# Moving the high-part rounding of the context copy and of the GELU output from GpSimd to ScalarE, with the semaphores re-counted

A Trainium2 kernel in raw Bass, reviewed for correctness before it was run.

## The reference

~~~python
import numpy as np
import jax
import jax.numpy as jnp
def _softmax(x, axis=-1):
    return jax.nn.softmax(x, axis=axis)
def _gelu(x):
    return jax.nn.gelu(x, approximate=True)
def _silu(x):
    return jax.nn.silu(x)
def _sigmoid(x):
    return jax.nn.sigmoid(x)
def _layernorm(x, axis=-1, eps=1e-05):
    m = jnp.mean(x, axis=axis, keepdims=True)
    v = jnp.var(x, axis=axis, keepdims=True)
    return (x - m) / jnp.sqrt(v + eps)
def _scatter_add(tgt, idx, src, axis=0):
    return tgt.at[idx].add(src)
def _segment_sum(src, seg, n):
    return jax.ops.segment_sum(src, seg, n)
kernel_name = 'mk_xattn_seq_d2_seqx_r8_d2d27d'
def setup_inputs(seed: int=0):
    np.random.seed(seed)
    _w = jnp.asarray
    def _rec_inputs():
        import jax
        import jax.numpy as jnp
        _rk = jax.random.key(seed)
        x = 7.22e-05 + 1 * jax.random.normal(jax.random.fold_in(_rk, 1), (4, 256, 256), jnp.float32)
        _lenS = 256 - jax.random.randint(jax.random.fold_in(_rk, 7), (4,), 0, max(1, 256 // 4) + 1, jnp.int32)
        _lenS2 = 512 - jax.random.randint(jax.random.fold_in(_rk, 8), (4,), 0, max(1, 512 // 4) + 1, jnp.int32)
        _ctx_2048P = jax.random.normal(jax.random.fold_in(_rk, 11), (4, 16, 256), jnp.float32)
        _ctx_2048c = jax.random.dirichlet(jax.random.fold_in(_rk, 511), 0.3 * jnp.ones((16,), jnp.float32), (4, 512))
        _ctx_2048t = jnp.einsum('bsk,bkd->bsd', _ctx_2048c, _ctx_2048P)
        _ctx_2048t = _ctx_2048t * jax.lax.rsqrt(jnp.mean(jnp.square(_ctx_2048t)) + 1e-12) * 0.953939
        ctx_2048 = 2.81802e-05 + 1.00001 * (_ctx_2048t + 0.3 * jax.random.normal(jax.random.fold_in(_rk, 611), (4, 512, 256), jnp.float32))
        _validS = jnp.arange(256)[None, :] < _lenS[:, None]
        _validS2 = jnp.arange(512)[None, :] < _lenS2[:, None]
        _causal = jnp.tril(jnp.ones((256, 256), dtype=bool))
        mask_BxS2_bf1 = jnp.ones((4, 512), dtype=bool)
        return (x, ctx_2048, mask_BxS2_bf1)
    x, ctx_2048, mask_BxS2_bf1 = _rec_inputs()
    def _L0_xattn_setup():
        import jax, jax.numpy as jnp
        import numpy as np
        D = 256
        H = 16
        HD = D // H
        INNER = 4 * D
        EPS = 1e-05
        def layer_norm(x, w, b):
            mu = jnp.mean(x, axis=-1, keepdims=True)
            var = jnp.mean(jnp.square(x - mu), axis=-1, keepdims=True)
            return (x - mu) * jax.lax.rsqrt(var + EPS) * w + b
        key = jax.random.key(seed)
        ks = jax.random.split(key, 12)
        B, LQ, LK = (4, 128, 256)
        std = 0.02
        inp = {'hidden_states': jax.random.normal(ks[0], (B, LQ, D), jnp.float32), 'encoder_hidden_states': jax.random.normal(ks[1], (B, LK, D), jnp.float32), 'encoder_attention_mask': jnp.ones((B, LK), dtype=bool), 'ln1_w': jnp.ones((D,), jnp.float32), 'ln1_b': jnp.zeros((D,), jnp.float32), 'q_w': jax.random.normal(ks[2], (D, D), jnp.float32) * std, 'q_b': jnp.zeros((D,), jnp.float32), 'k_w': jax.random.normal(ks[3], (D, D), jnp.float32) * std, 'k_b': jnp.zeros((D,), jnp.float32), 'v_w': jax.random.normal(ks[4], (D, D), jnp.float32) * std, 'v_b': jnp.zeros((D,), jnp.float32), 'cproj_w': jax.random.normal(ks[5], (D, D), jnp.float32) * std, 'cproj_b': jnp.zeros((D,), jnp.float32), 'ln2_w': jnp.ones((D,), jnp.float32), 'ln2_b': jnp.zeros((D,), jnp.float32), 'fc_w': jax.random.normal(ks[6], (D, INNER), jnp.float32) * std, 'fc_b': jnp.zeros((INNER,), jnp.float32), 'proj_w': jax.random.normal(ks[7], (INNER, D), jnp.float32) * std, 'proj_b': jnp.zeros((D,), jnp.float32)}
        return inp
    _L0_xattn_all = _L0_xattn_setup()
    _L0_xattn_in = {k: v for k, v in _L0_xattn_all.items() if k in ('ln1_w', 'ln1_b', 'q_w', 'q_b', 'k_w', 'k_b', 'v_w', 'v_b', 'cproj_w', 'cproj_b', 'ln2_w', 'ln2_b', 'fc_w', 'fc_b', 'proj_w', 'proj_b')}
    del _L0_xattn_all
    def _L1_xattn_setup():
        import jax, jax.numpy as jnp
        import numpy as np
        H = 256
        B, L, S = (4, 512, 10)
        key = jax.random.key(seed)
        k1, k2, k3, k4, k5, k6 = jax.random.split(key, 6)
        scale = 1.0 / np.sqrt(H)
        return {'h_english': jax.random.normal(k1, (B, L, H), dtype=jnp.float32), 'h_lojban': jax.random.normal(k2, (B, S, H), dtype=jnp.float32), 'w_q': jax.random.normal(k3, (H, H), dtype=jnp.float32) * scale, 'w_k': jax.random.normal(k4, (H, H), dtype=jnp.float32) * scale, 'w_v': jax.random.normal(k5, (H, H), dtype=jnp.float32) * scale, 'w_o': jax.random.normal(k6, (H, H), dtype=jnp.float32) * scale, 'alpha': jnp.float32(0.1)}
    _L1_xattn_all = _L1_xattn_setup()
    _L1_xattn_in = {k: v for k, v in _L1_xattn_all.items() if k in ('w_q', 'w_k', 'w_v', 'w_o', 'alpha')}
    del _L1_xattn_all
    return {'x': x, 'ctx_2048': ctx_2048, 'mask_BxS2_bf1': mask_BxS2_bf1, 'L0_xattn_ln1_w': _L0_xattn_in['ln1_w'], 'L0_xattn_ln1_b': _L0_xattn_in['ln1_b'], 'L0_xattn_q_w': _L0_xattn_in['q_w'], 'L0_xattn_q_b': _L0_xattn_in['q_b'], 'L0_xattn_k_w': _L0_xattn_in['k_w'], 'L0_xattn_k_b': _L0_xattn_in['k_b'], 'L0_xattn_v_w': _L0_xattn_in['v_w'], 'L0_xattn_v_b': _L0_xattn_in['v_b'], 'L0_xattn_cproj_w': _L0_xattn_in['cproj_w'], 'L0_xattn_cproj_b': _L0_xattn_in['cproj_b'], 'L0_xattn_ln2_w': _L0_xattn_in['ln2_w'], 'L0_xattn_ln2_b': _L0_xattn_in['ln2_b'], 'L0_xattn_fc_w': _L0_xattn_in['fc_w'], 'L0_xattn_fc_b': _L0_xattn_in['fc_b'], 'L0_xattn_proj_w': _L0_xattn_in['proj_w'], 'L0_xattn_proj_b': _L0_xattn_in['proj_b'], 'L1_xattn_w_q': _L1_xattn_in['w_q'], 'L1_xattn_w_k': _L1_xattn_in['w_k'], 'L1_xattn_w_v': _L1_xattn_in['w_v'], 'L1_xattn_w_o': _L1_xattn_in['w_o'], 'L1_xattn_alpha': _L1_xattn_in['alpha']}
def reference(x, ctx_2048, mask_BxS2_bf1, L0_xattn_ln1_w, L0_xattn_ln1_b, L0_xattn_q_w, L0_xattn_q_b, L0_xattn_k_w, L0_xattn_k_b, L0_xattn_v_w, L0_xattn_v_b, L0_xattn_cproj_w, L0_xattn_cproj_b, L0_xattn_ln2_w, L0_xattn_ln2_b, L0_xattn_fc_w, L0_xattn_fc_b, L0_xattn_proj_w, L0_xattn_proj_b, L1_xattn_w_q, L1_xattn_w_k, L1_xattn_w_v, L1_xattn_w_o, L1_xattn_alpha):
    import jax
    import jax.numpy as jnp
    def _L0_xattn_ref(hidden_states, encoder_hidden_states, encoder_attention_mask, ln1_w, ln1_b, q_w, q_b, k_w, k_b, v_w, v_b, cproj_w, cproj_b, ln2_w, ln2_b, fc_w, fc_b, proj_w, proj_b):
        import jax, jax.numpy as jnp
        import numpy as np
        D = 256
        H = 16
        HD = D // H
        INNER = 4 * D
        EPS = 1e-05
        def layer_norm(x, w, b):
            mu = jnp.mean(x, axis=-1, keepdims=True)
            var = jnp.mean(jnp.square(x - mu), axis=-1, keepdims=True)
            return (x - mu) * jax.lax.rsqrt(var + EPS) * w + b
        B, LQ, _ = hidden_states.shape
        LK = encoder_hidden_states.shape[1]
        residual = hidden_states
        x = layer_norm(hidden_states, ln1_w, ln1_b)
        q = (x @ q_w + q_b).reshape(B, LQ, H, HD).transpose(0, 2, 1, 3)
        k = (encoder_hidden_states @ k_w + k_b).reshape(B, LK, H, HD).transpose(0, 2, 1, 3)
        v = (encoder_hidden_states @ v_w + v_b).reshape(B, LK, H, HD).transpose(0, 2, 1, 3)
        scale = 1.0 / np.sqrt(HD).astype(np.float32)
        scores = jnp.einsum('bhqd,bhkd->bhqk', q, k) * scale
        mask = encoder_attention_mask[:, None, None, :]
        mask_value = jnp.finfo(scores.dtype).min
        scores = jnp.where(mask, scores, mask_value)
        attn = jax.nn.softmax(scores, axis=-1)
        out = jnp.einsum('bhqk,bhkd->bhqd', attn, v)
        out = out.transpose(0, 2, 1, 3).reshape(B, LQ, D)
        out = out @ cproj_w + cproj_b
        hidden = out + residual
        residual = hidden
        y = layer_norm(hidden, ln2_w, ln2_b)
        y = jax.nn.gelu(y @ fc_w + fc_b, approximate=True)
        y = y @ proj_w + proj_b
        return residual + y
    def _L1_xattn_ref(h_english, h_lojban, w_q, w_k, w_v, w_o, alpha):
        import jax, jax.numpy as jnp
        import numpy as np
        H = 256
        B, L, S = (4, 512, 10)
        h = h_english.shape[-1]
        q = jnp.einsum('blh,oh->blo', h_english, w_q)
        k = jnp.einsum('bsh,oh->bso', h_lojban, w_k)
        v = jnp.einsum('bsh,oh->bso', h_lojban, w_v)
        scores = jnp.einsum('blh,bsh->bls', q, k) / jnp.sqrt(jnp.float32(h))
        probs = jax.nn.softmax(scores, axis=-1)
        context = jnp.einsum('bls,bsh->blh', probs, v)
        delta = jnp.einsum('blh,oh->blo', context, w_o)
        return h_english + alpha * delta
    x = _L0_xattn_ref(x, ctx_2048, mask_BxS2_bf1, L0_xattn_ln1_w, L0_xattn_ln1_b, L0_xattn_q_w, L0_xattn_q_b, L0_xattn_k_w, L0_xattn_k_b, L0_xattn_v_w, L0_xattn_v_b, L0_xattn_cproj_w, L0_xattn_cproj_b, L0_xattn_ln2_w, L0_xattn_ln2_b, L0_xattn_fc_w, L0_xattn_fc_b, L0_xattn_proj_w, L0_xattn_proj_b)
    x = _L1_xattn_ref(x, ctx_2048, L1_xattn_w_q, L1_xattn_w_k, L1_xattn_w_v, L1_xattn_w_o, L1_xattn_alpha)
    return x
_drawn_inputs = setup_inputs
def setup_inputs(seed=0):
    import zlib
    import numpy as np
    out = dict(_drawn_inputs(seed))
    spreads = {'L0_xattn_ln1_w': (1.0, 0.6),
     'L0_xattn_ln1_b': (0.0, 0.8),
     'L0_xattn_q_b': (0.0, 0.8),
     'L0_xattn_k_b': (0.0, 0.8),
     'L0_xattn_v_b': (0.0, 0.1),
     'L0_xattn_cproj_b': (0.0, 0.1),
     'L0_xattn_ln2_w': (1.0, 0.6),
     'L0_xattn_ln2_b': (0.0, 0.735),
     'L0_xattn_fc_b': (0.0, 0.1),
     'L0_xattn_proj_b': (0.0, 0.1)}
    factors = {'L0_xattn_q_w': 8.0, 'L0_xattn_k_w': 8.0, 'L1_xattn_w_q': 2.855, 'L1_xattn_w_k': 2.856}
    for name, (base, spread) in spreads.items():
        noise = np.random.default_rng([zlib.crc32(name.encode()), seed]).standard_normal(out[name].shape)
        drawn = base * np.exp(spread * noise) if base else spread * noise
        out[name] = jnp.asarray(drawn.astype(out[name].dtype))
    for name, factor in factors.items():
        out[name] = (out[name] * factor).astype(out[name].dtype)
    return out
~~~

## The kernel before

This version passed the check below.

Parts that the change does not touch are left out, as marked.

~~~python
from contextlib import ExitStack
import concourse.bass as bass
from concourse import mybir
F32 = mybir.dt.float32
F32R = mybir.dt.float32r
BF16 = mybir.dt.bfloat16
U8 = mybir.dt.uint8
ACT = mybir.ActivationFunctionType
ALU = mybir.AluOpType
AX = mybir.AxisListType
P = 128
B, LQ, D = 4, 256, 256
LK = 512
H, HD = 16, 16
INNER = 4 * D
EPS = 1e-5
GELU_SCALE = (2.0 / 3.141592653589793) ** 0.5
GELU_CUBIC = 0.044715
DC = D // P
TQ = LQ // P
TK = LK // P
FC = INNER // P
GH = 4
NG = H // GH
HC = P // HD
SLOTS = 8
VW = HD + 1
TERMS_Q = (0, 0, 1, 0, 1, 2)
TERMS_K = (0, 1, 0, 2, 1, 0)
ROW_MASK = len(TERMS_Q) * HD
ROW_MAX = ROW_MASK + 1
ROWS = ROW_MAX + 3 * GH
MASKED = 2.0 ** 126
Q_SCALE = HD ** -0.5
L1_SCALE = D ** -0.5
NS = NG * SLOTS
START = 7
V_AT = {36: 0, 38: 1}
LN1_AT = 7
PRE_AT = {8: 0, 10: 1, 12: 2, 14: 3, 16: 4, 24: 5}
POST_AT = {7: "OT", 9: "NT", 10: "CP", 11: "CT0", 12: "CT1", 13: "ZT", 14: "F0", 16: "F1", 18: "F2", 20: "F3",
           24: "PJ0", 25: "PJ1", 26: "PJ2", 27: "PJ3", 29: "HT", 31: "G", 32: "S0", 33: "S1", 34: "PT0",
           35: "PT1", 36: "PC", 37: "DL"}
GELU_CUBE, GELU_TANH, GELU_Y = 1, 2, 3
LOAD_AT, STORE_AT = 8, 38
MAX_TILES = ((0, 1), (2, 3), (4,), (5,), (6,), (7,), (), ())
SPLIT_AT, ROWS_AT, O_AT = 5, 7, 5
U_ZT, U_CT, U_Q, U_K, U_V, PRE_USES = 0, 1, 3, 4, 6, 8
(W_OT, W_NT, W_CP, W_CT, W_ZT, W_F, W_PJ, W_HT, W_G, W_S, W_PT, W_PC, W_DL,
 POST_USES) = 0, 2, 3, 4, 6, 7, 11, 12, 13, 14, 16, 18, 19, 20
POST_SPLITS = [W_NT, W_CT, W_CT + 1, W_ZT, W_HT, W_G, W_PT, W_PT + 1, W_PC]
PRE_SPLITS = [U_ZT, U_CT, U_CT + 1]
V_VB, V_LN1W, V_LN1B, V_LN2W, V_LN2B, V_FCB, VECS = 0, 2, 4, 6, 8, 10, 18
STACK_DMAS = 2 * len(TERMS_Q) + 1
def build(nc, x, ctx, mask, ln1_w, ln1_b, q_w, q_b, k_w, k_b, v_w, v_b, cproj_w, cproj_b, ln2_w, ln2_b,
          fc_w, fc_b, proj_w, proj_b, l1_q, l1_k, l1_v, l1_o, alpha, out):
    with ExitStack() as stack:
        def sb(name, shape, dt=F32):
            return stack.enter_context(nc.sbuf_tensor(name, shape, dt))
        def ps(name, shape):
            return stack.enter_context(nc.psum_tensor(name, shape, F32))
        def sem(name):
            return stack.enter_context(nc.semaphore(name))
        ident = sb("ident", [P, P])
        ident_b = sb("ident_b", [P, P], BF16)
        sel_small = sb("sel_small", [3 * GH, GH])
# ... lines 67 to 110 left out
        z2 = sb("z2", [P, TQ, D])
        pcx = sb("pcx", [P, TK, D])
        pc = pair("pc", [P, TK, D])
        pT = pair("pT", [P, DC, LK])
        aT = pair("aT", [P, DC, LQ])
        rden = sb("rden", [P, TQ, H])
        fx = sb("fx", [P, 2, 2 * LQ])
        y = pair("y", [P, FC, LQ])
        stat1 = sb("stat1", [P, 4, TQ])
        sel = fx[0:3 * GH].rearrange("p a n -> p (a n)").bitcast(BF16).rearrange("p (h n) -> p h n", h=GH)
        ft = pcx[:].rearrange("p (t k) d -> p t (k d)", t=2)
        prob1 = pcx[:].rearrange("p (t k) d -> p t (k d)", t=TQ)
        p1T = [t[:, 0:TK, :] for t in y]
        mixT = [t[:, TK:TK + DC, :] for t in y]
# ... lines 125 to 140 left out
        x_in, mask_in, cx_in = sem("x_in"), sem("mask_in"), sem("cx_in")
        h_in, pcx_in, h_free = sem("h_in"), sem("pcx_in"), sem("h_free")
        sel_in = sem("sel_in")
        pool_step = sem("pool_step")
        consts = sem("consts")
        dve_const = sem("dve_const")
        vec_ps, vec_done = sem("vec_ps"), sem("vec_done")
        bq_ps, bq_done, prep_ps, prep_done = sem("bq_ps"), sem("bq_done"), sem("prep_ps"), sem("prep_done")
        w_hi, w_lo = sem("w_hi"), sem("w_lo")
        wp_done, prep_step = sem("wp_done"), sem("prep_step")
        ln1_step, z1_done = sem("ln1_step"), sem("z1_done")
        rstd1, rstd2 = sem("rstd1"), sem("rstd2")
        pre_full, pre_free, pre_hi = sem("pre_full"), sem("pre_free"), sem("pre_hi")
        mask_done, row_done = sem("mask_done"), sem("row_done")
        qr_done, qm_done, q_parts = sem("qr_done"), sem("qm_done"), sem("q_parts")
        kh_done, kr_done, km_done, k_parts = (
            sem("kh_done"), sem("kr_done"), sem("km_done"), sem("k_parts"))
        stacked = [sem("stacked0"), sem("stacked1")]
        s1_full, s1_free = sem("s1_full"), sem("s1_free")
        s2_full, s2_free = sem("s2_full"), sem("s2_free")
        max_step, max_split, rows_ps, rows_in = sem("max_step"), sem("max_split"), sem("rows_ps"), sem("rows_in")
        pv_done, o_done = sem("pv_done"), sem("o_done")
        post_full = [sem("post_full0"), sem("post_full1")]
        post_free = [sem("post_free0"), sem("post_free1")]
        post_hi = sem("post_hi")
        cx_split, xb_done, rden_done = sem("cx_split"), sem("xb_done"), sem("rden_done")
        h1_done, ln2_step, z2_done, hb_done = sem("h1_done"), sem("ln2_step"), sem("z2_done"), sem("hb_done")
        square, cube_step, cube, tanh_done = sem("square"), sem("cube_step"), sem("cube"), sem("tanh_done")
        y_done, y_hi, y_split = sem("y_done"), sem("y_hi"), sem("y_split")
        max1, d_step = sem("max1"), sem("d_step")
        def await_(eng, s, n):
            if not isinstance(n, int) or n > 0:
                eng.wait_ge(s, n)
        def await_alone(eng, s, n):
            await_(eng, s, n)
            if not isinstance(n, int):
                eng.nop(nofuse=True)
        def post_use(b, n):
            return n % 2, POST_USES // 2 * b + n // 2 + 1
        def by_head(ap):
            return ap.rearrange("p (c h d) -> p c d h", c=DC, h=HC)
        def parts_of(ap):
            return ap.rearrange("p (c d h) -> p c d h", c=DC, h=HC)
        def chunk(i):
            return slice(i * P, (i + 1) * P)
        block = stack.enter_context(nc.Block())
        def run(eng, iteration, prologue, epilogue):
# ... lines 188 to 202 left out
        def _(sp):
            def load_pre(b):
                await_alone(sp, pre_full, PRE_USES * (b - 1) + 1)
                sp.dma_start(xz[:], x[b].rearrange("(p t) d -> p t d", t=TQ)).then_inc(x_in, 16)
                await_alone(sp, row_done, b)
                sp.dma_start(mask_u[:], mask[b:b + 1, :].partition_broadcast(P) if isinstance(b, int)
                             else mask[bass.ds(b, 1), :].partition_broadcast(P)).then_inc(mask_in, 16)
                await_alone(sp, pre_full, PRE_USES * (b - 1) + 3)
                sp.dma_start(cx[:], ctx[b].rearrange("(p k) d -> p k d", k=TK)).then_inc(cx_in, 16)
            def stack_heads(b, c):
                heads = slice(c * HC, (c + 1) * HC)
                await_alone(sp, s2_full, NS * (b - 1) + SLOTS * (2 * c + 2))
                await_alone(sp, q_parts, b + 1)
                for i, part in enumerate(TERMS_Q):
                    sp.dma_start(q_stack[i * HD:(i + 1) * HD, heads, :], qp[:, part, c, :]).then_inc(stacked[c], 16)
                await_alone(sp, row_done, b + 1)
                sp.dma_start(k_stack[ROW_MASK:ROW_MASK + 1, heads, :],
                             mask_row[0:1, :].unsqueeze(1).to_broadcast([1, HC, LK])).then_inc(stacked[c], 16)
                await_alone(sp, k_parts, 2 * b + c + 1)
                for i, part in enumerate(TERMS_K):
                    sp.dma_start(k_stack[i * HD:(i + 1) * HD, heads, :], kp[:, part, c, :]).then_inc(stacked[c], 16)
# ... lines 224 to 257 left out
        def _(pe):
# ... lines 259 to 322 left out
            def post(b, step):
# ... lines 324 to 332 left out
                if step in ("CT0", "CT1"):
                    c = int(step[2])
                    pe.wait_ge(pcx_in, 16 * (b + 1))
                    o = open_(W_CT + c)
                    for k in range(TK):
# ... lines 338 to 369 left out
                elif step[0] == "F":
                    i = int(step[1])
                    ready(W_ZT)
                    o = open_(W_F + i)
# ... lines 374 to 378 left out
                elif step[:2] == "PJ":
                    i = int(step[2])
                    t, half = i // 2, i % 2
                    if i < 2:
# ... lines 383 to 391 left out
                    for c in range(DC):
                        mm = product(o[:, c * LQ:(c + 1) * LQ], wa, lambda w, k: w[:, k, chunk(c)],
                                     aT, lambda v, k: v[:, k, :], DC)
                    fill(mm, W_G)
                elif step in ("S0", "S1"):
                    t = int(step[1])
                    ready(W_G)
                    o = open_(W_S + t)
                    mm = product(o, gT, lambda v, k: v[:, k, chunk(t)], pT, lambda v, k: v[:, k, :], DC)
                    fill(mm, W_S + t)
                elif step in ("PT0", "PT1"):
                    i = int(step[2])
                    ready(W_S)
                    ready(W_S + 1)
                    o = open_(W_PT + i)
                    for j in range(2):
                        for t in range(TQ):
                            mm = pe.transpose(o[:, j * LQ + t * P:j * LQ + (t + 1) * P],
                                              prob1[:, t, chunk(2 * i + j)], ident[:])
                    fill(mm, W_PT + i)
                elif step == "PC":
                    pe.wait_ge(cx_split, 2 * (b + 1))
                    ready(W_PT)
                    ready(W_PT + 1)
                    o = open_(W_PC)
                    for c in range(DC):
                        mm = product(o[:, c * LQ:(c + 1) * LQ], pc, lambda v, k: v[:, k, chunk(c)],
                                     p1T, lambda v, k: v[:, k, :], TK)
                    fill(mm, W_PC)
            def prologue():
                pe.wait_ge(consts, 2)
                pe.wait_ge(vec_in, 16 * 8)
                pe.transpose(s2[:, 0, 0:VECS], vec_rows[:], ident[0:VECS, 0:VECS]).then_inc(vec_ps, 1)
                pre(0, U_ZT)
                pe.wait_ge(wq_in, 16)
                pe.wait_ge(vec_done, 2)
                for k in range(DC):
                    mm = pe.matmul(s2[0:1, 1, 0:D], vecs[:, V_LN1B + k:V_LN1B + k + 1], raw_q[:, k, :],
                                   start=k == 0, stop=k == DC - 1)
                mm.then_inc(bq_ps, 1)
                for n in range(U_CT, U_CT + DC):
                    pre(0, n)
                pe.wait_ge(bq_done, 2)
# ... lines 435 to 481 left out
            def attend(b, g, s, part):
                if part == 0:
                    nb, ng = ahead(b, g)
                    if not (isinstance(nb, int) and nb == B):
                        for i in MAX_TILES[s]:
                            max_tile(nb, ng, i)
# ... lines 488 to 515 left out
        def _(act):
            def pre(b, n):
                act.wait_ge(pre_full, PRE_USES * b + n + 1)
                if n < U_Q:
                    dst = zT[0][:].rearrange("p c n -> p (c n)") if n == U_ZT else cT[0][:, n - U_CT, :]
                    act.activation(dst, pre_ps[:], ACT.Copy).then_inc(pre_hi, 1)
                elif n == U_Q:
                    await_(act, stacked[0], 16 * STACK_DMAS * b)
# ... lines 524 to 530 left out
                    act.wait_ge(qr_done, b + 1)
                    act.activation(qp[:, 1, :, :], qf[:], ACT.Copy).then_inc(qm_done, 1)
                elif n < U_V:
                    c = n - U_K
                    await_(act, stacked[c], 16 * STACK_DMAS * b)
                    act.wait_ge(pre_free, PRE_USES * b + n + 1)
                    act.activation(kp[:, 0, c, :], kf[:], ACT.Copy).then_inc(kh_done, 1)
                    act.wait_ge(kr_done, 2 * b + c + 1)
                    act.activation(kp[:, 1, c, :], kf[:], ACT.Copy).then_inc(km_done, 1)
                else:
                    i = n - U_V
                    await_(act, pv_done, NG * b)
                    act.activation(vals[:, 2 * i:2 * i + 2, :, 0:HD],
                                   pre_ps[:].rearrange("p (t h d) -> p t h d", t=2, h=H), ACT.Copy).then_inc(pre_free, 1)
            def rows(b, g):
                act.wait_ge(rows_ps, NG * b + g + 1)
                act.activation(q_stack[ROW_MASK:ROWS, g * GH:(g + 1) * GH, :],
                               om_rows[ROW_MASK:ROWS, :].unsqueeze(1).to_broadcast([ROWS - ROW_MASK, GH, LQ]),
                               ACT.Copy).then_inc(rows_in, 1)
            def exp(b, g, s):
                if s == 0:
# ... lines 552 to 556 left out
            def o_out(b, g):
                act.wait_ge(pv_done, NG * b + g + 1)
                act.activation(oT[:, g, :], om[:, 0:LQ], ACT.Copy).then_inc(o_done, 1)
            def post(b, step):
                def full(n):
# ... lines 562 to 564 left out
                def high(dst, n):
                    act.activation(dst.rearrange("p c n -> p (c n)"), full(n), ACT.Copy).then_inc(post_hi, 1)
                if step in ("CT0", "CT1"):
                    c = int(step[2])
                    act.activation(pT[0][:, c, :], full(W_CT + c), ACT.Copy).then_inc(post_hi, 1)
                elif step in ("NT", "ZT", "HT"):
                    high(aT[0][:], {"NT": W_NT, "ZT": W_ZT, "HT": W_HT}[step])
                elif step[0] == "F":
                    i = int(step[1])
                    ps_ = full(W_F + i)
                    if i >= 2:
                        act.wait_ge(y_split, 4 * b + i - 1)
                    for j in range(2):
                        a = act.activation(fx[:, i % 2, j * LQ:(j + 1) * LQ], ps_[:, j * LQ:(j + 1) * LQ], ACT.Identity,
                                           bias=bf[:, 2 * i + j:2 * i + j + 1])
                    a.then_inc(post_free[(W_F + i) % 2], 1)
                elif step == "G":
                    high(gT[0], W_G)
                elif step in ("S0", "S1"):
                    t = int(step[1])
                    ps_ = full(W_S + t)
                    act.wait_ge(max1, 2 * b + t + 1)
                    act.wait_ge(cx_split, 2 * b + 2)
                    act.activation(prob1[:, t, :], ps_, ACT.Exp, bias=stat1[:, 0, t:t + 1],
                                   accum_out=stat1[:, 1, t:t + 1]).then_inc(post_free[(W_S + t) % 2], 1)
                elif step in ("PT0", "PT1"):
                    i = int(step[2])
                    high(p1T[0][:, 2 * i:2 * i + 2, :], W_PT + i)
                elif step == "PC":
                    high(mixT[0], W_PC)
            def gelu_tanh(b, i):
                act.wait_ge(cube, 4 * b + i + 1)
                act.activation(ft[:, i % 2, :], ft[:, i % 2, :], ACT.Tanh, scale=GELU_SCALE).then_inc(tanh_done, 1)
            def load_post(b):
                act.wait_ge(h_free, 16 * (b + 1))
                act.dma_start(h[:], x[b].rearrange("(p t) d -> p t d", t=TQ)).then_inc(h_in, 16)
                act.dma_start(pcx[:], ctx[b].rearrange("(p k) d -> p k d", k=TK)).then_inc(pcx_in, 16)
            def store(b):
                bank, count = post_use(b, W_DL)
                act.wait_ge(post_free[bank], count + 1)
                act.dma_start(out[b].rearrange("(p t) d -> p t d", t=TQ), h[:]).then_inc(h_free, 16)
            def prologue():
                act.wait_ge(vec_done, 2)
                pre(0, U_ZT)
                act.wait_ge(wq_in, 16)
                for k in range(DC):
                    a = act.activation(parts_of(wq[0][:, k, :]), by_head(raw_q[:, k, :]), ACT.Copy, scale=lnq[:, k:k + 1])
                a.then_inc(w_hi, 1)
                for n in range(U_CT, U_CT + DC):
                    pre(0, n)
                act.wait_ge(wk_in, 16)
                for k in range(DC):
                    a = act.activation(parts_of(wk[0][:, k, :]), by_head(raw_k[:, k, :]), ACT.Copy)
                a.then_inc(w_hi, 1)
                act.wait_ge(bq_done, 4)
# ... lines 620 to 622 left out
                act.wait_ge(wv_in, 16)
                act.activation(wv[0][:], raw_v, ACT.Copy).then_inc(w_hi, 1)
                act.wait_ge(prep_ps, 1)
                act.activation(wa[0][:].rearrange("p c n -> p (c n)"), s2[:, 0, :], ACT.Copy, scale=L1_SCALE).then_inc(w_hi, 1)
                act.wait_ge(wc_in, 16)
                act.activation(wc[0][:], raw_c, ACT.Copy).then_inc(w_hi, 1)
                act.wait_ge(prep_ps, 4)
                act.activation(wo[0][:].rearrange("p c n -> p (c n)"), s1[:, 0, :], ACT.Copy).then_inc(w_hi, 1)
                act.wait_ge(wf_in, 16)
                for k in range(DC):
                    a = act.activation(wf[0][:, k, :], raw_f[:, k, :], ACT.Copy, scale=vecs[:, V_LN2W + k:V_LN2W + k + 1])
                a.then_inc(w_hi, 1)
                act.wait_ge(w_lo, 7)
                act.wait_ge(wp_done, 3)
                pre(0, U_V)
                pre(0, U_V + 1)
                rows(0, 0)
                for s in range(START):
                    attend(0, 0, s)
            def attend(b, g, s):
                nb, ng = ahead(b, g)
                if s == ROWS_AT and not (isinstance(nb, int) and nb == B):
                    rows(nb, ng)
                pb_, pg = behind(b, g)
                if s == O_AT and not (isinstance(pb_, int) and pb_ < 0):
                    o_out(pb_, pg)
                exp(b, g, s)
            def iteration(b, first, last):
                for at, ab, g, s, attends in slots(b, last):
                    if not first and at == LOAD_AT:
                        load_post(b - 1)
                    if not last and at in PRE_AT:
                        pre(b + 1, PRE_AT[at])
                    if not last and at in V_AT:
                        pre(b + 1, U_V + V_AT[at])
                    if not first:
                        if at in POST_AT:
                            post(b - 1, POST_AT[at])
                        if POST_AT.get(at - GELU_TANH, "")[:1] == "F":
                            gelu_tanh(b - 1, int(POST_AT[at - GELU_TANH][1]))
                    if attends:
                        attend(ab, g, s)
                    if not first and at == STORE_AT:
                        store(b - 1)
            def epilogue():
                load_post(B - 1)
                o_out(B - 1, NG - 1)
                for at in range(START, START + NS):
                    if at in POST_AT:
                        post(B - 1, POST_AT[at])
                    if POST_AT.get(at - GELU_TANH, "")[:1] == "F":
                        gelu_tanh(B - 1, int(POST_AT[at - GELU_TANH][1]))
                store(B - 1)
            run(act, iteration, prologue, epilogue)
        @block.vector
        def _(dve):
            def layer_norm(src, st, z, step, rstd, b, done):
                for t in range(TQ):
                    i = dve.bn_stats(st[:, t, 0:6], src[:, t, :])
                i.then_inc(step, 1)
                await_alone(dve, step, 3 * b + 1)
                for t in range(TQ):
                    i = dve.bn_aggr(st[:, t, 6:8], st[:, t, 0:6])
                i.then_inc(step, 1)
                dve.wait_ge(step, 3 * b + 2)
                dve.tensor_scalar(st[:, :, 8], st[:, :, 7], EPS, None, ALU.add).then_inc(step, 1)
                dve.wait_ge(rstd, b + 1)
                for t in range(TQ):
                    i = dve.tensor_scalar(z[:, t, :], src[:, t, :], st[:, t, 6:7], st[:, t, 8:9], ALU.subtract, ALU.mult)
                i.then_inc(done, 1)
            def norm_x(b):
                dve.wait_ge(x_in, 16 * (b + 1))
                layer_norm(xz, ln1, xz, ln1_step, rstd1, b, z1_done)
# ... lines 696 to 699 left out
            def pre(b, n):
                if n < U_Q:
                    i = PRE_SPLITS.index(n)
                    dve.wait_ge(pre_hi, len(PRE_SPLITS) * b + i + 1)
                    j = 0 if n == U_ZT else n - U_CT
                    dst, hi = [t[:].rearrange("p c n -> p (c n)") if n == U_ZT else t[:, j, :]
                               for t in ((zT[1], zT[0]) if n == U_ZT else (cT[1], cT[0]))]
                    dve.tensor_tensor(dst, pre_ps[:], hi.bitcast(F32), ALU.subtract).then_inc(pre_free, 1)
                elif n == U_Q:
                    dve.wait_ge(pre_free, PRE_USES * b + U_Q + 1)
                    dve.tensor_tensor(qf[:], qf[:], qp[:, 0, :, :], ALU.subtract).then_inc(qr_done, 1)
                elif n < U_V:
# ... lines 712 to 714 left out
                    await_(dve, k_parts, 2 * b + c)
                    dve.scalar_tensor_tensor(kf[:], pre_ps[:], bk[:, c:c + 1], mask_f[:], ALU.add, ALU.mult)\
                       .then_inc(pre_free, 1)
                    dve.wait_ge(pre_free, PRE_USES * b + n + 1)
# ... lines 719 to 724 left out
            def split_max(b, g):
# ... lines 726 to 736 left out
                dve.tensor_tensor(part[2], max_rest[:], part[1], ALU.subtract).then_inc(max_split, 1)
            def post(b, step):
                def full(n):
                    bank, count = post_use(b, n)
                    dve.wait_ge(post_full[bank], count)
                    return post_ps[:, bank, :]
                def low(dst, hi, n):
                    dve.wait_ge(post_hi, len(POST_SPLITS) * b + POST_SPLITS.index(n) + 1)
                    dve.tensor_tensor(dst, post_ps[:, n % 2, :].rearrange("p (c n) -> p c n", c=dst.shape[1]),
                                      hi.bitcast(F32), ALU.subtract).then_inc(post_free[n % 2], 1)
                if step in ("CT0", "CT1"):
                    c = int(step[2])
                    low(pT[1][:, c:c + 1, :], pT[0][:, c:c + 1, :], W_CT + c)
                elif step == "OT":
                    for t in range(TQ):
                        o = full(W_OT + t).rearrange("p (h e) -> p h e", h=H)
                        dve.reciprocal(rden[:, t, :], o[:, :, HD]).then_inc(rden_done, 1)
                        dve.wait_ge(rden_done, 2 * b + t + 1)
                        dve.tensor_tensor(z2[:, t, :].rearrange("p (h d) -> p h d", h=H), o[:, :, 0:HD],
                                          rden[:, t, :].unsqueeze(2).to_broadcast([P, H, HD]), ALU.mult)\
# ... lines 757 to 759 left out
                elif step == "CP":
                    o = full(W_CP)
                    dve.wait_ge(xb_done, b + 1)
                    dve.tensor_tensor(h[:].rearrange("p t n -> p (t n)"), o, h[:].rearrange("p t n -> p (t n)"), ALU.add)\
                       .then_inc(post_free[W_CP % 2], 1)
# ... lines 765 to 782 left out
                elif step == "DL":
# ... lines 784 to 787 left out
                    dve.wait_ge(d_step, 2 * b + 1)
                    dve.tensor_scalar(stat1[:, 3, :], stat1[:, 2, :], alpha_c[:, 0:1], None, ALU.mult).then_inc(d_step, 1)
                    dve.wait_ge(d_step, 2 * b + 2)
                    o = full(W_DL)
# ... lines 792 to 795 left out
            def gelu_cube(b, i):
                f = ft[:, i % 2, :]
                dve.wait_ge(square, 4 * b + i + 1)
                dve.tensor_scalar(f, f, GELU_CUBIC, 1.0, ALU.mult, ALU.add).then_inc(cube_step, 1)
                dve.wait_ge(cube_step, 4 * b + i + 1)
                dve.tensor_tensor(f, f, fx[:, i % 2, :], ALU.mult).then_inc(cube, 1)
            def gelu_y(b, i):
                dve.wait_ge(tanh_done, 4 * b + i + 1)
                dve.scalar_tensor_tensor(fx[:, i % 2, :], ft[:, i % 2, :], 1.0, fx[:, i % 2, :], ALU.add, ALU.mult)\
                   .then_inc(y_done, 1)
            def low_weights(dst, src, hi, n):
                dve.wait_ge(w_hi, n)
                return dve.tensor_tensor(dst, src, hi.bitcast(F32), ALU.subtract).then_inc(w_lo, 1)
            def prologue():
                dve.memset(max_cols[:], 0.0).then_inc(dve_const, 1)
# ... lines 811 to 818 left out
                dve.wait_ge(vec_done, 1)
                dve.tensor_scalar(lnq[:], vecs[:, V_LN1W:V_LN1W + DC], Q_SCALE, None, ALU.mult).then_inc(vec_done, 1)
                pre(0, U_ZT)
                take_mask(0)
# ... lines 823 to 840 left out
                dve.wait_ge(bq_ps, 2)
                dve.tensor_scalar(bq[:], s2[:, 1, D:D + DC], Q_SCALE, None, ALU.mult).then_inc(bq_done, 1)
                dve.tensor_copy(bk[:], s2[:, 1, D + DC:D + 2 * DC]).then_inc(bq_done, 1)
                pre(0, U_Q)
# ... lines 845 to 861 left out
                for k in range(DC):
                    i = dve.scalar_tensor_tensor(wf[1][:, k, :], raw_f[:, k, :], vecs[:, V_LN2W + k:V_LN2W + k + 1],
                                                 wf[0][:, k, :].bitcast(F32), ALU.mult, ALU.subtract)
                i.then_inc(w_lo, 1)
                for s in range(SLOTS):
# ... lines 867 to 870 left out
            def attend(b, g, s):
                nb, ng = ahead(b, g)
                if not (isinstance(nb, int) and nb == B):
                    for i in MAX_TILES[s]:
                        take_max(nb, ng, i)
                    if s == SPLIT_AT:
                        split_max(nb, ng)
            def post_slot(b, at):
                if at in POST_AT:
                    post(b, POST_AT[at])
                if POST_AT.get(at - GELU_CUBE, "")[:1] == "F":
                    gelu_cube(b, int(POST_AT[at - GELU_CUBE][1]))
                if POST_AT.get(at - GELU_Y, "")[:1] == "F":
                    gelu_y(b, int(POST_AT[at - GELU_Y][1]))
            def iteration(b, first, last):
                for at, ab, g, s, attends in slots(b, last):
# ... lines 887 to 895 left out
                    if not first:
                        post_slot(b - 1, at)
            def epilogue():
                for at in range(START, START + NS):
                    post_slot(B - 1, at)
            run(dve, iteration, prologue, epilogue)
        @block.gpsimd
        def _(pool):
            def rstd(st, step, b, done):
                pool.wait_ge(step, 3 * b + 3)
                pool.tensor_tensor(st[:, :, 8], st[:, :, 8], minus_half[:], ALU.pow).then_inc(done, 1)
            def mask_row_of(b):
                await_alone(pool, mask_done, b + 1)
                for c in range(2):
                    await_alone(pool, stacked[c], 16 * STACK_DMAS * b)
                pool.tensor_scalar(mask_row[:], mask_f[0:1, :], -1.0, MASKED, ALU.add, ALU.mult).then_inc(row_done, 1)
            def pre(b, n):
                if n == U_Q:
                    mask_row_of(b)
                    pool.wait_ge(qm_done, b + 1)
                    pool.tensor_tensor(qp[:, 2, :, :], qf[:], qp[:, 1, :, :], ALU.subtract).then_inc(q_parts, 1)
                elif U_K <= n < U_V:
                    c = n - U_K
                    pool.wait_ge(km_done, 2 * b + c + 1)
                    pool.tensor_tensor(kp[:, 2, c, :], kf[:], kp[:, 1, c, :], ALU.subtract).then_inc(k_parts, 1)
            def post(b, step):
                if step == "OT":
                    pool.wait_ge(h_in, 16 * (b + 1))
                    pool.tensor_tensor(h[:], h[:], cb[:].unsqueeze(1).to_broadcast([P, TQ, D]), ALU.add).then_inc(xb_done, 1)
                    await_alone(pool, pcx_in, 16 * (b + 1))
                    pool.tensor_scalar(pc[0][:], pcx[:], 1.0, None, ALU.mult).then_inc(cx_split, 1)
                    pool.wait_ge(cx_split, 2 * b + 1)
                    pool.tensor_tensor(pc[1][:], pcx[:], pc[0][:].bitcast(F32), ALU.subtract).then_inc(cx_split, 1)
                elif step == "CP":
                    rstd(ln2, ln2_step, b, rstd2)
                    pool.wait_ge(z2_done, b + 1)
                    pool.tensor_tensor(h[:], h[:], pb[:].unsqueeze(1).to_broadcast([P, TQ, D]), ALU.add).then_inc(hb_done, 1)
                elif step[0] == "F":
                    i = int(step[1])
                    bank, count = post_use(b, W_F + i)
                    pool.wait_ge(post_free[bank], count + 1)
                    pool.tensor_tensor(ft[:, i % 2, :], fx[:, i % 2, :], fx[:, i % 2, :], ALU.mult).then_inc(square, 1)
            def gelu_split(b, i):
                await_alone(pool, y_done, 4 * b + i + 1)
                hi, lo = [t[:, 2 * i:2 * i + 2, :].rearrange("p c n -> p (c n)") for t in y]
                pool.tensor_scalar(hi, fx[:, i % 2, :], 1.0, None, ALU.mult).then_inc(y_hi, 1)
                pool.wait_ge(y_hi, 4 * b + i + 1)
                pool.tensor_tensor(lo, fx[:, i % 2, :], hi.bitcast(F32), ALU.subtract).then_inc(y_split, 1)
            def post_slot(b, at):
                if POST_AT.get(at - GELU_Y, "")[:1] == "F":
                    gelu_split(b, int(POST_AT[at - GELU_Y][1]))
                if at in POST_AT:
                    post(b, POST_AT[at])
            def prologue():
                pool.memset(ident[:], 0.0).then_inc(pool_step, 1)
                pool.memset(sel_small[:], 1.0).then_inc(pool_step, 1)
                pool.wait_ge(pool_step, 2)
                pool.affine_select(out=ident[:], in_=ident[:], compare_op=ALU.not_equal, fill=1.0, base=0,
                                   pattern=[[-1, P]], channel_multiplier=1).then_inc(pool_step, 1)
                pool.affine_select(out=sel_small[:], in_=sel_small[:], compare_op=ALU.is_ge, fill=0.0, base=0,
                                   pattern=[[-3, GH]], channel_multiplier=1).then_inc(pool_step, 1)
                pool.memset(minus_half[:], -0.5).then_inc(pool_step, 1)
                pool.wait_ge(pool_step, 5)
                pool.affine_select(out=sel_small[:], in_=sel_small[:], compare_op=ALU.is_ge, fill=0.0, base=2,
                                   pattern=[[3, GH]], channel_multiplier=-1).then_inc(pool_step, 1)
                pool.tensor_scalar(ident_b[:], ident[:], 1.0, None, ALU.mult).then_inc(consts, 1)
                rstd(ln1, ln1_step, 0, rstd1)
                pool.wait_ge(pool_step, 6)
                pool.tensor_scalar(sel[:], sel_small[:].unsqueeze(2).to_broadcast([3 * GH, GH, LK]), 1.0, None, ALU.mult)\
                    .then_inc(consts, 1)
                pool.wait_ge(vec_done, 1)
                pool.tensor_scalar(h[:, :, 0:P], vecs[:, V_VB:V_VB + DC].unsqueeze(2).to_broadcast([P, DC, P]), 1.0, None, ALU.mult)\
                    .then_inc(prep_step, 1)
                for n in (U_Q, U_K, U_K + 1):
                    pre(0, n)
                pool.wait_ge(wp_in, 16)
                pool.tensor_scalar(raw_p, raw_p, 0.5, None, ALU.mult).then_inc(wp_done, 1)
                pool.wait_ge(wp_done, 1)
                pool.tensor_scalar(wp[0][:], raw_p, 1.0, None, ALU.mult).then_inc(wp_done, 1)
                pool.wait_ge(wp_done, 2)
                pool.tensor_tensor(wp[1][:], raw_p, wp[0][:].bitcast(F32), ALU.subtract).then_inc(wp_done, 1)
            def iteration(b, first, last):
                for at in range(START, START + NS):
# ... lines 979 to 982 left out
                    if not first:
                        post_slot(b - 1, at)
            def epilogue():
                for at in range(START, START + NS):
                    post_slot(B - 1, at)
            run(pool, iteration, prologue, epilogue)
_INS = ["x", "ctx_2048", "mask_BxS2_bf1", "L0_xattn_ln1_w", "L0_xattn_ln1_b", "L0_xattn_q_w", "L0_xattn_q_b",
# ... lines 990 to 992 left out
def kernel(**inputs):
# ... lines 994 to 999 left out
    for name in _INS:
# ... lines 1001 to 1006 left out
        args.append(nc.dram_tensor(f"in_{name}_dram", a.shape, _mybir.dt.from_np(a.dtype), kind="ExternalInput").ap())
    args.append(nc.dram_tensor("out_0_dram", (B, LQ, D), _mybir.dt.float32, kind="ExternalOutput").ap())
# ... lines 1009 to 1012 left out
~~~

## The change

The split of `pcx` into `pc[0]`/`pc[1]` and of the GELU output into `y[0]`/`y[1]` used to run entirely on GpSimd, two passes each. ScalarE now writes the high parts with `ACT.Copy`, signalling `cx_high` and `y_hi`, and GpSimd only subtracts to make the low parts. `cx_split` therefore counts once per batch. ScalarE's post work is gathered into one `post_slot`, used by both the loop and the epilogue, and the context low part moves to GpSimd's `CT1` step.

~~~diff
--- before.py
+++ after.py
@@ -41,9 +41,9 @@
 POST_AT = {7: "OT", 9: "NT", 10: "CP", 11: "CT0", 12: "CT1", 13: "ZT", 14: "F0", 16: "F1", 18: "F2", 20: "F3",
            24: "PJ0", 25: "PJ1", 26: "PJ2", 27: "PJ3", 29: "HT", 31: "G", 32: "S0", 33: "S1", 34: "PT0",
            35: "PT1", 36: "PC", 37: "DL"}
 GELU_CUBE, GELU_TANH, GELU_Y = 1, 2, 3
-LOAD_AT, STORE_AT = 8, 38
+LOAD_AT, CX_HIGH_AT, STORE_AT = 8, 12, 38
 MAX_TILES = ((0, 1), (2, 3), (4,), (5,), (6,), (7,), (), ())
 SPLIT_AT, ROWS_AT, O_AT = 5, 7, 5
 U_ZT, U_CT, U_Q, U_K, U_V, PRE_USES = 0, 1, 3, 4, 6, 8
 (W_OT, W_NT, W_CP, W_CT, W_ZT, W_F, W_PJ, W_HT, W_G, W_S, W_PT, W_PC, W_DL,
@@ -162,9 +162,9 @@
         pv_done, o_done = sem("pv_done"), sem("o_done")
         post_full = [sem("post_full0"), sem("post_full1")]
         post_free = [sem("post_free0"), sem("post_free1")]
         post_hi = sem("post_hi")
-        cx_split, xb_done, rden_done = sem("cx_split"), sem("xb_done"), sem("rden_done")
+        cx_high, cx_split, xb_done, rden_done = sem("cx_high"), sem("cx_split"), sem("xb_done"), sem("rden_done")
         h1_done, ln2_step, z2_done, hb_done = sem("h1_done"), sem("ln2_step"), sem("z2_done"), sem("hb_done")
         square, cube_step, cube, tanh_done = sem("square"), sem("cube_step"), sem("cube"), sem("tanh_done")
         y_done, y_hi, y_split = sem("y_done"), sem("y_hi"), sem("y_split")
         max1, d_step = sem("max1"), sem("d_step")
@@ -409,9 +409,9 @@
                             mm = pe.transpose(o[:, j * LQ + t * P:j * LQ + (t + 1) * P],
                                               prob1[:, t, chunk(2 * i + j)], ident[:])
                     fill(mm, W_PT + i)
                 elif step == "PC":
-                    pe.wait_ge(cx_split, 2 * (b + 1))
+                    pe.wait_ge(cx_split, b + 1)
                     ready(W_PT)
                     ready(W_PT + 1)
                     o = open_(W_PC)
                     for c in range(DC):
@@ -583,9 +583,9 @@
                 elif step in ("S0", "S1"):
                     t = int(step[1])
                     ps_ = full(W_S + t)
                     act.wait_ge(max1, 2 * b + t + 1)
-                    act.wait_ge(cx_split, 2 * b + 2)
+                    act.wait_ge(cx_split, b + 1)
                     act.activation(prob1[:, t, :], ps_, ACT.Exp, bias=stat1[:, 0, t:t + 1],
                                    accum_out=stat1[:, 1, t:t + 1]).then_inc(post_free[(W_S + t) % 2], 1)
                 elif step in ("PT0", "PT1"):
                     i = int(step[2])
@@ -594,8 +594,22 @@
                     high(mixT[0], W_PC)
             def gelu_tanh(b, i):
                 act.wait_ge(cube, 4 * b + i + 1)
                 act.activation(ft[:, i % 2, :], ft[:, i % 2, :], ACT.Tanh, scale=GELU_SCALE).then_inc(tanh_done, 1)
+            def gelu_high(b, i):
+                act.wait_ge(y_done, 4 * b + i + 1)
+                act.activation(y[0][:, 2 * i:2 * i + 2, :].rearrange("p c n -> p (c n)"), fx[:, i % 2, :], ACT.Copy)\
+                   .then_inc(y_hi, 1)
+            def post_slot(b, at):
+                if POST_AT.get(at - GELU_Y, "")[:1] == "F":
+                    gelu_high(b, int(POST_AT[at - GELU_Y][1]))
+                if POST_AT.get(at - GELU_TANH, "")[:1] == "F":
+                    gelu_tanh(b, int(POST_AT[at - GELU_TANH][1]))
+                if at == CX_HIGH_AT:
+                    act.wait_ge(pcx_in, 16 * (b + 1))
+                    act.activation(pc[0][:], pcx[:], ACT.Copy).then_inc(cx_high, 1)
+                if at in POST_AT:
+                    post(b, POST_AT[at])
             def load_post(b):
                 act.wait_ge(h_free, 16 * (b + 1))
                 act.dma_start(h[:], x[b].rearrange("(p t) d -> p t d", t=TQ)).then_inc(h_in, 16)
                 act.dma_start(pcx[:], ctx[b].rearrange("(p k) d -> p k d", k=TK)).then_inc(pcx_in, 16)
@@ -655,24 +669,18 @@
                         pre(b + 1, PRE_AT[at])
                     if not last and at in V_AT:
                         pre(b + 1, U_V + V_AT[at])
                     if not first:
-                        if at in POST_AT:
-                            post(b - 1, POST_AT[at])
-                        if POST_AT.get(at - GELU_TANH, "")[:1] == "F":
-                            gelu_tanh(b - 1, int(POST_AT[at - GELU_TANH][1]))
+                        post_slot(b - 1, at)
                     if attends:
                         attend(ab, g, s)
                     if not first and at == STORE_AT:
                         store(b - 1)
             def epilogue():
                 load_post(B - 1)
                 o_out(B - 1, NG - 1)
                 for at in range(START, START + NS):
-                    if at in POST_AT:
-                        post(B - 1, POST_AT[at])
-                    if POST_AT.get(at - GELU_TANH, "")[:1] == "F":
-                        gelu_tanh(B - 1, int(POST_AT[at - GELU_TANH][1]))
+                    post_slot(B - 1, at)
                 store(B - 1)
             run(act, iteration, prologue, epilogue)
         @block.vector
         def _(dve):
@@ -921,11 +929,10 @@
             def post(b, step):
                 if step == "OT":
                     pool.wait_ge(h_in, 16 * (b + 1))
                     pool.tensor_tensor(h[:], h[:], cb[:].unsqueeze(1).to_broadcast([P, TQ, D]), ALU.add).then_inc(xb_done, 1)
-                    await_alone(pool, pcx_in, 16 * (b + 1))
-                    pool.tensor_scalar(pc[0][:], pcx[:], 1.0, None, ALU.mult).then_inc(cx_split, 1)
-                    pool.wait_ge(cx_split, 2 * b + 1)
+                elif step == "CT1":
+                    pool.wait_ge(cx_high, b + 1)
                     pool.tensor_tensor(pc[1][:], pcx[:], pc[0][:].bitcast(F32), ALU.subtract).then_inc(cx_split, 1)
                 elif step == "CP":
                     rstd(ln2, ln2_step, b, rstd2)
                     pool.wait_ge(z2_done, b + 1)
@@ -935,11 +942,9 @@
                     bank, count = post_use(b, W_F + i)
                     pool.wait_ge(post_free[bank], count + 1)
                     pool.tensor_tensor(ft[:, i % 2, :], fx[:, i % 2, :], fx[:, i % 2, :], ALU.mult).then_inc(square, 1)
             def gelu_split(b, i):
-                await_alone(pool, y_done, 4 * b + i + 1)
                 hi, lo = [t[:, 2 * i:2 * i + 2, :].rearrange("p c n -> p (c n)") for t in y]
-                pool.tensor_scalar(hi, fx[:, i % 2, :], 1.0, None, ALU.mult).then_inc(y_hi, 1)
                 pool.wait_ge(y_hi, 4 * b + i + 1)
                 pool.tensor_tensor(lo, fx[:, i % 2, :], hi.bitcast(F32), ALU.subtract).then_inc(y_split, 1)
             def post_slot(b, at):
                 if POST_AT.get(at - GELU_Y, "")[:1] == "F":
~~~

## The check

The check is the build for the chip, then a run in the instruction-level simulator with its race detector on. The run must end, and the outputs must be finite and agree with the reference within bounds. The ways it can end:

A. it passes
B. a data race: two accesses to the same memory (SBUF, PSUM or DRAM) that nothing orders, a PSUM bank conflict among them
C. a semaphore race: a wait that different increments can meet, or an increment or clear that is not ordered with a wait and can change what the wait sees
D. deadlock or hang: instructions wait on each other for ever, whether the build finds the cycle, the simulator stops, or the run times out
E. NaN or inf turns up in an output or on the way
F. wrong values: finite, but they differ from the reference by more than the check allows
G. a read of memory that was never written or still holds another tile's data, or an access out of bounds
H. the build refuses the kernel: no space, an operand or instruction that the hardware rules do not allow, or a check of the builder such as low-precision accumulation
I. the chip stops the program with an error

## The review, before the run

**`pcx`, aliased by `ft` and `prob1` (highest risk).**
- ACT issues the load in `load_post` at slot 8. At slot 12 it waits `pcx_in, 16 * (b + 1)`, then reads `pcx`.
- Pool dropped its own `pcx_in` wait. It now waits `cx_high, b + 1`, which ACT raises only after that wait, so the load is still ordered transitively.
- The first overwrite is Pool's F0 square at slot 14. ACT's read is finished because Pool waited `cx_high` at slot 12. Pool's own read of `pcx` comes earlier on the same queue, as it did before the change.
- PE's CT transposes of `pcx` are covered by F0's `post_free` wait. ACT frees that bank only after PE's later F0 product.
- ACT's `prob1` write waits `cx_split, b + 1`, so Pool's subtraction has finished reading.

**`pc`.**
- PE's PC step waits `cx_split, b + 1`. The chain `pcx_in` → `cx_high` → `cx_split` covers both halves.
- For reuse, ACT writes `pc[0]` for the next batch only after its own `high(mixT[0], W_PC)` waited for PE's PC product. It also waited on `cx_split` at S0. Pool's `pc[1]` write follows through `cx_high`. Safe.

**`y` and `fx`.**
- DVE `gelu_y` raises `y_done`. ACT `gelu_high` writes `y[0]` and raises `y_hi`. Pool waits `y_hi, 4 * b + i + 1` and raises `y_split`. Each rises four times per batch.
- Pool no longer waits `y_done`, but reaches it through `y_hi`. This also orders Pool's F2 overwrite of `ft[:, 0]` after DVE read it.
- ACT F2 and F3 overwrite `fx` after `y_split` reaches `4b+1` and `4b+2`. Those values follow both ACT's high read and Pool's low read.
- `p1T` and `mixT` alias `y`. The new write to `y[0]` descends from PE's F product, hence from the previous batch's PC and DL on the in-order PE.

**Counts.** `cx_split` has one increment per batch, and all visible waits changed from `2b+2` to `b+1`. `2b+1` is gone. `cx_high` has one producer and one consumer. Slot 12 occurs once in the loop's slots and once in the epilogue range 7..38.

**Deadlock, slot by slot.**

| Slot | ACT | Depends on |
|---|---|---|
| 16 | tanh0, then F1 | DVE cube0 at 15, Pool F0 at 14 |
| 17 | high0 | DVE y0 at 17, tanh0 at 16 |
| 18 | tanh1, then F2 | Pool split0 at 17, ACT high0 at 17 |
| 19 | high1 | DVE y1 at 19, tanh1 at 18 |
| 20 | tanh2, then F3 | DVE cube2 at 19, Pool split1 at 19 |
| 21, 23 | high2, high3 | tanh2 at 20, tanh3 at 22 |

- Putting tanh before the F step closes no cycle, since tanh i never needs F i+1.
- ACT now waits on DVE within one slot, before its own `attend`. DVE's max tiles in that slot need PE's `max_tile`, which opens PE's part 0 and so precedes any use of that slot's exponentials. S0 already waits on same-slot DVE work through `max1`.
- Pool's new slot-12 wait needs ACT only up to slot 12, and no visible ACT work up to slot 12 needs Pool's slot 12 or later.

**Build.** ACT Copy with loop-valued waits already appears in `o_out`. Pool `tensor_tensor` with a plain loop-valued wait appears with `z2_done`. The new instructions use the same operands Pool accepted, all in SBUF. One more semaphore stays below the 256 on the core, of which some are reserved.

**Numerics.** The low part subtracts the stored high part, so the split remains self-consistent. ACT already writes the high halves of `zT`, `pT` and `aT` this way.

**Prologue aliases.** ACT waits `w_lo, 7` and `wp_done, 3` before any loop work, so staged weights sharing memory with `y` or `pc` would already be consumed.

**Least trust.** The same-slot ACT wait on `y_done` rests on PE and DVE slot ordering that is partly left out. A `cx_split` wait in the omitted lines would hang if it kept the old count, but no other reader of `pc` or overwriter of `pcx` appears to need one.

A 0.89, B 0.04, C 0.01, D 0.03, E 0.005, F 0.01, G 0.005, H 0.01, I 0.00
Forecast: A

## The result

The version failed with a data race.

~~~text
RaceCondition: Single-core race (core 0)
WRITE(pcx) without proper synchronization with prior op READ(pcx) which is Pool instruction #32, but this WRITE is only synchronized with Pool instructions through #30.
Prior Instruction I-3889 :  PL TensorTensor wait:S[cx_high]>=R[Pool_Pool_run_fori_3861_i_snap_3864] out=[dt.float32r@pc_l_set:[[1024, 128], [1, 1024]]] in=[dt.float32@pcx_set:[[1024, 128], [1, 1024]], dt.float32@pc_h_set:[[1024, 128], [1, 1024]]] op=AluOpType.subtract  update:S[cx_split]++1
Current Instruction I-3908 :  PL TensorTensor wait:S[post_free1]>=R[Pool_tmp_3905] out=[dt.float32@pcx_set:[[1024, 128], [1, 512]]] in=[dt.float32@fx_set:[[1024, 128], [1, 512]], dt.float32@fx_set:[[1024, 128], [1, 512]]] op=AluOpType.mult  update:S[square]++1
~~~

## The repair

A later version passed the same check. Against the failing version:

~~~diff
--- before.py
+++ after.py
@@ -934,18 +934,20 @@
                     pool.wait_ge(cx_high, b + 1)
                     pool.tensor_tensor(pc[1][:], pcx[:], pc[0][:].bitcast(F32), ALU.subtract).then_inc(cx_split, 1)
                 elif step == "CP":
                     rstd(ln2, ln2_step, b, rstd2)
                     pool.wait_ge(z2_done, b + 1)
                     pool.tensor_tensor(h[:], h[:], pb[:].unsqueeze(1).to_broadcast([P, TQ, D]), ALU.add).then_inc(hb_done, 1)
                 elif step[0] == "F":
                     i = int(step[1])
                     bank, count = post_use(b, W_F + i)
+                    if i < 2:
+                        pool.wait_ge(cx_split, b + 1)
                     pool.wait_ge(post_free[bank], count + 1)
                     pool.tensor_tensor(ft[:, i % 2, :], fx[:, i % 2, :], fx[:, i % 2, :], ALU.mult).then_inc(square, 1)
             def gelu_split(b, i):
                 hi, lo = [t[:, 2 * i:2 * i + 2, :].rearrange("p c n -> p (c n)") for t in y]
                 pool.wait_ge(y_hi, 4 * b + i + 1)
                 pool.tensor_tensor(lo, fx[:, i % 2, :], hi.bitcast(F32), ALU.subtract).then_inc(y_split, 1)
             def post_slot(b, at):
                 if POST_AT.get(at - GELU_Y, "")[:1] == "F":
                     gelu_split(b, int(POST_AT[at - GELU_Y][1]))
~~~

## Why

The race lies between two GpSimd instructions. The reader is the context subtraction, now at step `CT1`: `pool.tensor_tensor(pc[1][:], pcx[:], pc[0][:].bitcast(F32), ALU.subtract).then_inc(cx_split, 1)`. The writer is a GELU square: `pool.tensor_tensor(ft[:, i % 2, :], fx[:, i % 2, :], fx[:, i % 2, :], ALU.mult)`. They share memory because `ft = pcx[:].rearrange("p (t k) d -> p t (k d)", t=2)`.

The message names a square that waits on `post_free1`. `W_F` is 7 and the bank is `n % 2`, so F0 and F2 use bank 1. F2 comes after Pool's wait on `y_hi` for i = 0. That wait descends from the first square, which follows the subtraction on Pool. The instruction reported is therefore F0, writing `ft[:, 0]`.

The detector does not take position on the Pool queue as proof that an earlier Pool instruction has finished. It wants a semaphore that returns to Pool and descends from that instruction or a later compute instruction, or an explicit drain on Pool. In the version before, such a return existed, though no printed line names it as protection for `pcx`:

- Slot 7, `OT`: Pool issues the subtraction.
- Slot 10, `CP`: `rstd(ln2, ln2_step, b, rstd2)` issues Pool's `pow`, which raises `rstd2`.
- `layer_norm` on VectorE waits `dve.wait_ge(rstd, b + 1)` before raising its `done` semaphore. Pool then runs `pool.wait_ge(z2_done, b + 1)`. The DVE call that joins `rstd2` to `z2_done` is left out, but the names match the signature.
- Slot 14, `F0`: the square is issued.

The return covered the `pow` and everything before it on Pool, so it covered the subtraction. The change moved the subtraction from slot 7 to slot 12, past that return. The visible Pool post order from slot 10 is now `pow`, `h` plus `pb`, subtraction, F0 square.

The message says the write is synchronized only through #30 and that the read is #32. That fits #30 being the `pow` and #31 the `h` addition, provided the left-out Pool lines put nothing between them. The new wait on `cx_high` brings knowledge of ScalarE's copy, not of the subtraction behind it. The visible waits on `cx_split` are ScalarE's at slots 32 and 33 and PE's at slot 36, all after F0. F0's wait on `post_free` returns through PE's F0 product and ScalarE's bias pass, and the message shows that it brings nothing newer than #30.

The repair adds one condition in Pool's F branch: `if i < 2:` followed by `pool.wait_ge(cx_split, b + 1)`. The subtraction raises `cx_split` once per batch, so `b + 1` is the value for this batch's subtraction. The square can no longer start before that read has completed. This is a real ordering and not a silenced check. It cannot hang, because the subtraction stands earlier on the same queue and its own wait has already been met.

The wait at i = 0 is the one that acts. By the code, Pool has already passed the same value by i = 1, so that second wait is redundant. Restricting the wait to i = 0 is not run. Nothing else in the repair differs from the failing version. The moves of `pc[0]` and `y[0]` to ScalarE, `post_slot` and the new counts stayed and passed.

## On a chip

Probably only the checker objects: both instructions cover all 128 partitions, and the Trainium skill's "GPSIMD Engine Reference" says each Q7 core serves the same 16 partitions in every instruction and starts the next when its own share is done. Each core would then have read its part of `pcx` before overwriting it. This rests on that page and the printed access patterns; no chip run is shown.

## The review in hindsight

The review found the right buffer, alias and overwriter: "The first overwrite is Pool's F0 square at slot 14." The step that went wrong is "Pool's own read of `pcx` comes earlier on the same queue, as it did before the change."

Two things were taken without checking. Queue order was treated as completion, although the kernel puts waits between dependent Pool instructions, for example `pool.wait_ge(wp_done, 1)`. And "as it did before the change" overlooks what the move crossed. The read used to precede `CP` at slot 10, where Pool's `pow` raises `rstd2` and Pool then waits on `z2_done`. At `CT1`, slot 12, it comes after that return.

Listing Pool's waits from slot 12 to slot 14 and asking which of them descends from `cx_split` would have shown the gap. The visible `cx_split` waiters sit at slots 32, 33 and 36. The review closed only the cross-engine half of the hazard, ScalarE's read through `cx_high` and PE's through `post_free`. It then gave least trust to the same-slot `y_done` wait, which held when the repaired version passed.

## What to carry to other kernels

When an instruction moves later within its own engine's stream, list the semaphore round trips it has crossed, because one of them may have been the only thing ordering it before a later overwrite. For each aliased buffer, check reader and overwriter on the same engine as strictly as a cross-engine pair: find a wait that descends from the increment of the reader or of a later compute instruction on its engine, or an explicit drain. A wait that proves a neighbouring engine's read is finished says nothing about the read issued behind that wait.
